# A change to a kernel

A Trainium2 kernel in raw Bass. Each change is traced through the code before it is run; then its result is given, and at the end why.

## The inputs

From the reference program:

~~~python
kernel_name = 'mk_adj_preln_d4_adj_r2_98d958'
~~~

The reference program's inputs, by name, type and shape:

~~~text
x: float32 [5120, 64]
adj: float32 [5120, 5120]
L0_gnn_W_u: float32 [64, 64]
L0_gnn_diag_u: float32 [2048]
L0_gnn_par_u: float32 [2]
L0_gnn_W_i: float32 [64, 64]
L0_gnn_diag_i: float32 [3072]
L0_gnn_par_i: float32 [2]
L0_gnn_ln_gamma: float32 [64]
L0_gnn_ln_beta: float32 [64]
L2_gnn_weights: float32 [4, 64, 64]
L2_gnn_bias: float32 [64]
L3_gnn_W: float32 [64, 64]
L3_gnn_b: float32 [64]
~~~

## The kernel

This version passes the check below. Parts that the changes do not touch are left out, as marked.

~~~python
import concourse.bass as bass
from concourse import mybir
from contextlib import ExitStack
import numpy as np
F32 = mybir.dt.float32
ALU = mybir.AluOpType
ACT = mybir.ActivationFunctionType
AX = mybir.AxisListType
P = 128
N = 5120
D = 64
U = 2048
B = 512
SUB = B // P
NB = N // B
NT = N // P
ROWS = NB // 2
CH = 2 * SUB
PAIR = 2 * B
COLS = NT // 2
PER_ROW = CH // 2
CHUNKS = 6
GW = CHUNKS * P
NG = -(-N // GW)
CHUNKS_LAST = NT - (NG - 1) * CHUNKS
TURN_BANKS = 4
TURN_EARLY = {3: (0, 6), 5: (1, 6), 8: (2, 2)}
BEGUN = 2
SUMS_WITHIN = {5: 0, 7: 1, 10: 2}
SUMS_AHEAD = 4
X_PARTS = [(0, 2), (2, 5), (5, 10)]
PASSES = 5
MOVED_BANK = 3
VECTOR_FROM, VECTOR_LAST = 2, 0
VECTOR_CHUNKS = 1
EARLY_SLOTS = 1
LATE_SLOTS = 4
SLOTS = EARLY_SLOTS + NB + LATE_SLOTS
KEPT = CHUNKS_LAST // 2
ONCE = SLOTS + KEPT
AT_START = [0] + list(range(EARLY_SLOTS + NB, SLOTS)) + [ONCE] + list(range(EARLY_SLOTS + NB - KEPT, EARLY_SLOTS + NB))
OPEN_BANKS = 5
EPS = 1e-5
SQ = 32
STAGE_WORDS = CHUNKS * PAIR
TILE_WORDS = 2 * PAIR
class Chain:
    def __init__(self, eng, sem):
        self.eng, self.sem, self.n = eng, sem, 0
    def step(self, ins):
        ins.then_inc(self.sem, 1)
        self.n += 1
        self.eng.wait_ge(self.sem, self.n)
LAG = [7, 7, 7, 12]
NORM, MAKE = 3, 4
WEIGH = {0: 7, 3: 5}
READY = [11, 4, 4, 8, None]
WEIGHED = (0, 3)
KEPT_FROM = 12
EARLY_FROM, EARLY_EVERY, EARLY_ROWS = 2, 2, 2
def kept_slot(m, j):
    return SLOTS + j if m == 0 else EARLY_SLOTS + (m - 1) * KEPT + j
class Plan:
    def __init__(self):
        self.tiles = []
        self.step_tile = []
        self.rows = []
        self.row_no, self.end_step, self.ended = {}, {}, {}
        self.duals_in = {}
        self.first_own, self.last_own, self.first_dual, self.last_dual = {}, {}, {}, {}
# ... lines 71 to 160 left out
        free = {b: (0, None) for b in range(OPEN_BANKS)}
# ... lines 162 to 171 left out
            free[b] = (until, group)
        self.loads, self.slot, self.load_no, self.slot_before = [], {}, {}, {}
        empty = [(i - len(AT_START), j, None) for i, j in enumerate(AT_START)]
        for n, (p, m, k, _) in enumerate(self.tiles):
            if p == 0 and k >= COLS - KEPT:
                self.slot[n] = kept_slot(m, k - (COLS - KEPT))
                if m >= 1:
                    empty.append((self.used_no(n), self.slot[n], n))
        loads_of = {}
        for n in range(len(self.tiles)):
            if n not in self.slot:
                place = min(empty, key=lambda x: x[0])
                empty.remove(place)
                _, j, self.slot_before[n] = place
                loads_of[j] = loads_of.get(j, 0) + 1
                self.slot[n], self.load_no[n] = j, loads_of[j]
                self.loads.append(n)
                if j != ONCE:
                    empty.append((self.used_no(n), j, n))
    def early_in_row(self, order, m, left, step, ready, covered):
        p, early, since, taken = PASSES - 1, {}, 0, set()
        if order.index(m) < EARLY_FROM:
            return early
        for after in range(left - 1, 0, -1):
            step, since = step + 1, since + 1
            some = [(row, k) for row in order[:EARLY_ROWS] for k in reversed(range(COLS))
                    if k // PER_ROW < row and k not in covered[p, row] and (row, k) not in taken
                    and ready.get((p, k // PER_ROW), 1 << 30) <= step]
            if some and since >= EARLY_EVERY and (m != order[-1] or after >= READY[p - 1]):
                early[after], step, since = some[0], step + 1, 0
                taken.add(some[0])
        return early
    def used_no(self, n):
        return self.dual_no[n] if n in self.dual_no else self.own_no[n]
    def row_at(self, step, delay, *passes):
        r = self.ended.get(step - delay)
        return [] if r is None or self.rows[r][0] not in passes else [r]
def gnn_stack(nc, x_d, adj_d, wu_d, du_d, pu_d, wi_d, di_d, pi_d, gam_d, bet_d, w2_d, b2_d, w3_d, b3_d, out_d):
    plan = Plan()
    ctx = ExitStack()
    with ctx:
        def sb(name, shape, dt=F32, stack=ctx):
            return stack.enter_context(nc.sbuf_tensor(name, shape, dt))
        def sem(name):
            return ctx.enter_context(nc.semaphore(name))
        adj_t = nc.dram_tensor("adj_t", (ROWS, P, NT * PAIR), F32, kind="Internal").ap()
        staged = sb("staged", [P, 2 * STAGE_WORDS])
        X = sb("X", [P, NT, D])
        E = sb("E", [P, NT, D])
# ... lines 221 to 250 left out
        S = [cen[1][:, i * SUB:(i + 1) * SUB, :] for i in range(2)]
        diag_rows = t_t[0:NT, 0:P]
        over_last = [sb(f"over_last{j}", [P, TILE_WORDS]) for j in range(NB)]
        over_wide = [sb(f"over_wide{j}", [P, TILE_WORDS]) for j in range(EARLY_SLOTS)]
        R = sb("R", [P, NT, D])
        C12 = sb("C12", [P, 2, NT, D])
        feat_t = sb("feat_t", [P, B])
        part = sb("part", [P, ROWS, B])
        over_staged = [staged[:, j * TILE_WORDS:(j + 1) * TILE_WORDS] for j in range(LATE_SLOTS)]
        y_sb = [staged[:, LATE_SLOTS * TILE_WORDS + i * B:LATE_SLOTS * TILE_WORDS + (i + 1) * B] for i in range(2)]
        c12_flat = C12[:, :, :, :].rearrange("p w t d -> p (w t d)")
        over_c12 = [c12_flat[:, j * TILE_WORDS:(j + 1) * TILE_WORDS] for j in range(KEPT)]
        over_y = staged[:, LATE_SLOTS * TILE_WORDS:(LATE_SLOTS + 1) * TILE_WORDS]
        whole = [w[:, :] for w in over_wide + over_last] + over_staged + over_c12 + [over_y]
        out_rows = sq
        C1, C2 = C12[:, 0], C12[:, 1]
        turned = [ctx.enter_context(nc.psum_tensor(f"turned{i}", [P, B], F32)) for i in range(TURN_BANKS)]
        acc = [ctx.enter_context(nc.psum_tensor(f"acc{i}", [P, B], F32)) for i in range(2)]
        t_acc = ctx.enter_context(nc.psum_tensor("t_acc", [P, B], F32))
        t_rows = ctx.enter_context(nc.psum_tensor("t_rows", [P, B], F32))
        aux = [t_acc, t_rows]
        aux_rows = [a[:, :].rearrange("p (a d) -> p a d", d=D) for a in aux]
        open_bank = [acc[1][:, :], acc[0][:, :]] + [turned[i][:, :] for i in range(OPEN_BANKS - 2)]
        weigh_bank = [turned[TURN_BANKS - 1], t_rows]
# ... lines 275 to 277 left out
        z_at = (LATE_SLOTS * TILE_WORDS + 2 * B, LATE_SLOTS * TILE_WORDS + 3 * B)
        z_sb = [staged[:, z:z + B] for z in z_at]
        raw_in = [sem(f"raw_in{s}") for s in range(NB)]
        whole_in = [sem(f"whole_in{s}") for s in range(len(whole))]
        stored = [sem(f"stored{s}") for s in range(2)]
        kept_stored = [sem(f"kept_stored{j}") for j in range(2)]
        early_in = sem("early_in")
        late_in = sem("late_in")
        weights_ready = sem("weights_ready")
        x_in = [sem(f"x_in{i}") for i in range(len(X_PARTS))]
        diag_in = sem("diag_in")
        diag_turned = sem("diag_turned")
        diag_ready = sem("diag_ready")
        made = sem("made")
        chunk_turned = sem("chunk_turned")
        chunk_copied = sem("chunk_copied")
        bank_moved = sem("bank_moved")
        vector_turned = sem("vector_turned")
        used = sem("used")
# ... lines 297 to 314 left out
        multiplied = sem("multiplied")
# ... lines 316 to 326 left out
        weigh_saved = sem("weigh_saved")
        x_ready = sem("x_ready")
        deg_ready = sem("deg_ready")
        dis_ready = sem("dis_ready")
        out_ready = sem("out_ready")
        out_stored = [sem(f"out_stored{i}") for i in range(2)]
        dve_step = sem("dve_step")
        pool_step = sem("pool_step")
        adj_v = adj_d.rearrange("(m a p) k -> p m a k", a=SUB, p=P)
        x_v = x_d.rearrange("(t p) d -> p t d", p=P)
        out_v = out_d.rearrange("(m a p) d -> p m a d", a=CH, p=P)
        FEATURES = [R, E, C2, C1, R]
        UNITS = 2 * ROWS
        END_V = 2 * ROWS + 4
        LN_START = [("start", m) for m in range(NB)]
        LN_H = []
        for m in range(ROWS + 1):
            LN_H += [("h", m)] * (m < ROWS) + [("x", m - 1)] * (m >= 1)
        LN_PASS = [(p, m) for p, m in plan.rows if p in WEIGHED]
        LN_NO = {x: i for i, x in enumerate(LN_START + LN_H + LN_PASS)}
        CENTRED_NO = {x: i for i, x in enumerate([x for x in LN_START + LN_H + LN_PASS if x[0] != "h"])}
        Y_READ_NO = {}
# ... lines 349 to 351 left out
        BY_TENSOR = [r for r, (p, m) in enumerate(plan.rows) if p == 3 or r + 1 == len(plan.rows)]
        BY_VECTOR = [r for r in range(len(plan.rows)) if r not in BY_TENSOR]
        def y_node(r):
            rows = y_rows_bank[:, :] if r in BY_TENSOR else z_sb[r % 2]
            return rows.rearrange("p (a d) -> p a d", d=D)
        def features_no(p, m):
            return m + 1 if p == 0 else ROWS + plan.row_no[p - 1, m] + 1
        def mult_no(r, batch=0):
            q = plan.weigh_no[r]
            return 2 * q + batch + 1 if q < ROWS else ROWS + q + 1
        def read_no(r, batch=0, half=0):
            q = plan.weigh_no[r]
            return 4 * q + 2 * batch + half + 1 if q < ROWS else 3 * ROWS + q + 1
        def wait_loaded(eng, n):
            if n in plan.load_no:
                eng.wait_ge(whole_in[plan.slot[n]], 16 * plan.load_no[n])
        def chunks(g):
            return CHUNKS_LAST if g == NG - 1 else CHUNKS
        def chunk_no(g, u, i):
            return g * (UNITS * CHUNKS) + u * chunks(g) + i
        def unit_no(g, u):
            return g * UNITS + u
        def raw_of(g, m):
            return raw_last[:, m] if g == NG - 1 else raw[:, m]
        def pair_no(g, m):
            return g * ROWS + m
        def staged_pair(g, m):
            i = pair_no(g, m) % 2
            return staged[:, i * STAGE_WORDS:(i + 1) * STAGE_WORDS]
        def turned_into(g, u):
            if g == NG - 1:
                return whole[kept_slot(u // 2, u % 2)]
            half = STAGE_WORDS // 2
            return staged_pair(g, u // 2)[:, u % 2 * half:(u % 2 + 1) * half]
        def stored_by(g, u):
            if g == NG - 1:
                return kept_stored[u % 2], 16 * (u // 2 + 1)
            p = pair_no(g, u // 2)
            return stored[p % 2], 16 * (p // 2 + 1)
        def by_vector(g, m):
            return m < VECTOR_LAST if g == NG - 1 else pair_no(g, m) >= VECTOR_FROM
        def banks(g, m):
            return range(2 * chunks(g) - 2 * VECTOR_CHUNKS * by_vector(g, m))
        def is_moved(g, m, j):
            return j == MOVED_BANK and 0 < pair_no(g, m) < (NG - 1) * ROWS and not by_vector(g, m)
        PAIRS = [(g, m) for g in range(NG) for m in range(ROWS)]
        TURNS = [(g, m, j) for g, m in PAIRS for j in banks(g, m)]
        TURN_NO = {x: n for n, x in enumerate(TURNS)}
        MOVED_NO = {x: n + 1 for n, x in enumerate(x for x in TURNS if is_moved(*x))}
        COPIED_NO = {x: n + 1 for n, x in enumerate(x for x in TURNS if not is_moved(*x))}
        VECTOR_NO = {x: n + 1 for n, x in enumerate(x for x in PAIRS if by_vector(*x))}
        def last_turn(g, m, u):
            return [j for j in banks(g, m) if u == 1 or j < chunks(g)][-1]
        def wait_turned(eng, g, m):
            eng.wait_ge(chunk_turned, TURN_NO[g, m, banks(g, m)[-1]] + 1)
            if by_vector(g, m):
                eng.wait_ge(vector_turned, VECTOR_NO[g, m])
        def wait_copied(eng, g, m, u=1):
            eng.wait_ge(chunk_copied, COPIED_NO[g, m, last_turn(g, m, u)])
            if (g, m, MOVED_BANK) in MOVED_NO:
                eng.wait_ge(bank_moved, MOVED_NO[g, m, MOVED_BANK])
            if u == 1 and by_vector(g, m):
                eng.wait_ge(vector_turned, VECTOR_NO[g, m])
        def wait_stage_free(eng, g, m):
            p = pair_no(g, m) - 2
            if g < NG - 1 and p >= 0:
                eng.wait_ge(stored[p % 2], 16 * (p // 2 + 1))
                eng.wait_ge(used, 2 * p + 2)
        def sums_of(g, i):
            ahead = [(0, SUMS_AHEAD + 2 * i + j) for j in range(2)] if g == 0 else []
            behind = [(g + 1, 2 * i - 2 + j) for j in range(2)] if i >= 1 else [(g, NB - 2 + j) for j in range(2)]
            return [x for x in ahead if x[1] < NB] + [x for x in behind if 0 < x[0] < NG]
        PAIR_SUMS = [x for g in range(NG) for i in range(ROWS) for x in sums_of(g, i)]
        ACT_SUMS = [x for x in PAIR_SUMS if 0 < x[0] < NG - 1 or x[0] == NG - 1 and x[1] % 2 == 1 and x[1] < NB - 2]
        SUMS = [(0, m) for m in range(SUMS_AHEAD)] + [x for x in PAIR_SUMS if x not in ACT_SUMS]
        SUM_NO = {x: i + 1 for i, x in enumerate(SUMS)}
        ACT_SUM_NO = {x: SUB * (i + 1) for i, x in enumerate(ACT_SUMS)}
        def wait_summed(eng, g, m):
            if (g, m) in SUM_NO:
                eng.wait_ge(deg_summed, SUM_NO[g, m])
            else:
                eng.wait_ge(act_summed, ACT_SUM_NO[g, m])
        def of(m):
            return slice(m * SUB, (m + 1) * SUB)
        def of_pair(m):
            return slice(m * CH, (m + 1) * CH)
        def over_features(v, n=CH):
            return v.unsqueeze(2).broadcast_to([P, n, D])
        def over_nodes(v, n=CH):
            return v[:, :].unsqueeze(1).broadcast_to([P, n, D])
        def every_other(v, batch, odd):
            return v[:, batch * SUB:(batch + 1) * SUB, :].rearrange("p (i e) d -> p i e d", e=2)[:, :, odd, :]
        def weigh_view(odd):
            return weigh_bank[odd][:, :].rearrange("p (i w d) -> p i w d", i=2, w=4)
        ego_turning = [acc[0][:, 0:SUB * D], t_rows[:, 0:SUB * D]]
        ego_product = acc[1][:, 0:SUB * D].rearrange("p (a d) -> p a d", d=D)
        N_STEPS = plan.steps
        TOTAL_UNITS = NG * UNITS
        block = ctx.enter_context(nc.Block())
        @block.sync
        def _(sp):
            def load_x(i):
                t = slice(X_PARTS[i][0] * SUB, X_PARTS[i][1] * SUB)
                sp.dma_start(X[:, t, :], x_v[:, t, :]).then_inc(x_in[i], 16)
            def load_first(m):
                sp.dma_start(raw[:, m], adj_v[:, m, :, 0:GW]).then_inc(raw_in[m], 16)
            load_x(0)
            sp.dma_start(diag_rows[0:U // P, :], du_d.rearrange("(t p) -> t p", p=P)).then_inc(diag_in, 16)
            sp.dma_start(diag_rows[U // P:NT, :], di_d.rearrange("(t p) -> t p", p=P)).then_inc(diag_in, 16)
            load_x(1)
            load_first(0)
            load_x(2)
            for m in range(1, NB):
                load_first(m)
            def store(g, m):
                wait_copied(sp, g, m)
                at = g * CHUNKS * PAIR
                sp.dma_start(adj_t[m, :, at:at + STAGE_WORDS], staged_pair(g, m)).then_inc(stored_by(g, 2 * m)[0], 16)
            def store_kept(u):
                wait_copied(sp, NG - 1, u // 2, u % 2)
                at = (NG - 1) * CHUNKS * PAIR + u % 2 * TILE_WORDS
                sp.dma_start(adj_t[u // 2, :, at:at + TILE_WORDS], turned_into(NG - 1, u)).then_inc(stored_by(NG - 1, u)[0], 16)
            def load_next(g, m):
                wait_turned(sp, g, m // 2)
                wait_summed(sp, g, m)
                src = adj_v[:, m, :, (g + 1) * GW:(g + 1) * GW + chunks(g + 1) * P]
                sp.dma_start(raw_of(g + 1, m), src).then_inc(raw_in[m], 16)
            def load_turned(n):
                p, m, k, dual = plan.tiles[n]
                j = plan.slot[n]
                sp.dma_start(whole[j], adj_t[m, :, k * TILE_WORDS:(k + 1) * TILE_WORDS]).then_inc(whole_in[j], 16)
            def first_load(n):
                p, m, k, dual = plan.tiles[n]
                g = (2 * k + 1) // CHUNKS
                for u in (2 * m, 2 * m + 1):
                    sp.wait_ge(*stored_by(g, u))
                load_turned(n)
            store(0, 0)
            load_next(0, 0)
            load_next(0, 1)
            for g in range(NG - 1):
                for i in range(ROWS):
                    after = (g, i + 1) if i + 1 < ROWS else (g + 1, 0)
                    if after[0] < NG - 1:
                        load_next(after[0], 2 * after[1])
                        store(*after)
                        load_next(after[0], 2 * after[1] + 1)
            first = iter(plan.loads[:len(AT_START)])
            first_load(next(first))
            sp.wait_ge(*stored_by(NG - 2, UNITS - 3))
            sp.wait_ge(used, unit_no(NG - 2, UNITS - 2))
            for _ in range(STAGE_WORDS // TILE_WORDS):
                first_load(next(first))
            store_kept(0)
            store_kept(1)
            sp.wait_ge(*stored_by(NG - 2, UNITS - 1))
            sp.wait_ge(used, unit_no(NG - 1, 0))
            for _ in range(LATE_SLOTS + 1 - STAGE_WORDS // TILE_WORDS):
                first_load(next(first))
            for u in range(2, UNITS):
                if u == UNITS - 1:
                    wait_turned(sp, NG - 1, u // 2)
                    wait_summed(sp, NG - 1, u)
                    for n in first:
                        first_load(n)
                store_kept(u)
            for u in range(UNITS - 2, UNITS):
                sp.wait_ge(*stored_by(NG - 1, u))
            sp.wait_ge(used, TOTAL_UNITS)
            for n in plan.loads[len(AT_START):]:
                sp.wait_ge(multiplied, plan.used_no(plan.slot_before[n]))
                load_turned(n)
        @block.tensor
        def _(pe):
            def multiply(v, t, tile, count, bank, start, stop):
                for c in range(count):
                    for h in range(2):
                        last = nc.tensor.matmul(bank[h * D:(h + 1) * D, :], v[:, t + c, :],
                                                tile[:, (2 * c + h) * B:(2 * c + h + 1) * B],
                                                start=start and c == 0, stop=stop and c == count - 1)
                return last
            def products_for_t(g, m):
                pe.wait_ge(raw_in[m], g * 16 + 16)
                columns = chunks(g) * P // 2
                for a in range(SUB):
                    for h in range(2):
                        last = nc.tensor.matmul(t_acc[h * D:(h + 1) * D, 0:columns], E[:, m * SUB + a, :],
                                                raw_of(g, m)[:, a, h * columns:(h + 1) * columns],
                                                start=(m == 0 and a == 0), stop=(m == NB - 1 and a == SUB - 1))
                if m == NB - 1:
                    last.then_inc(t_done, 1)
            def wait_bank(x):
                if x in MOVED_NO:
                    pe.wait_ge(bank_moved, MOVED_NO[x])
                else:
                    pe.wait_ge(chunk_copied, COPIED_NO[x])
            def turn_banks(g, m, some):
                for j in some:
                    n = TURN_NO[g, m, j]
                    if n >= TURN_BANKS:
                        wait_bank(TURNS[n - TURN_BANKS])
                    c, h = divmod(j, 2)
                    for a in range(SUB):
                        b, sub = divmod(2 * a + h, SUB)
                        last = nc.tensor.transpose(turned[n % TURN_BANKS][:, a * P:(a + 1) * P],
                                                   raw_of(g, 2 * m + b)[:, sub, c * P:(c + 1) * P], ident[:, :])
                    last.then_inc(chunk_turned, 1)
            def turn_unit(g, u, some):
                turn_banks(g, u // 2, [u % 2 * chunks(g) + i for i in some if u % 2 * chunks(g) + i in banks(g, u // 2)])
# ... lines 561 to 590 left out
            def turn_t(g):
                pe.wait_ge(t_copied, g + 1)
                for b in range(chunks(g) // 2):
                    last = nc.tensor.transpose(t_rows[:, b * P:(b + 1) * P], t_t[:, b * P:(b + 1) * P], ident[:, :])
                last.then_inc(t_turned, 1)
            def rows_of_h(m):
                pe.wait_ge(h_added, (NG - 1) * ROWS + m + 1)
                if m >= 2:
                    pe.wait_ge(squared, LN_NO["h", m - 2] + 1)
                for a in range(SUB):
                    last = nc.tensor.matmul(aux[m % 2][:, a * P:(a + 1) * P], h_acc[:, m, a * P:(a + 1) * P],
                                            centring[:, :], start=True, stop=True)
                last.then_inc(h_rows, 1)
            def product_for_h(g, u):
                pair = pair_no(g, u // 2)
                if u % 2 == 0 and pair >= 2:
                    pe.wait_ge(h_added, pair - 1)
                multiply(t_cur, u % 2 * (chunks(g) // 2), turned_into(g, u), chunks(g) // 2, acc[pair % 2],
                         u % 2 == 0, u % 2 == 1).then_inc(used, 1)
            def group(g):
                for i in range(ROWS):
                    after = (g, i + 1) if i + 1 < ROWS else (g + 1, 0)
                    begun = BEGUN if (g, i) == (0, 0) else 0
                    turn_banks(*after, range(begun, TURN_BANKS))
                    if i == 0:
                        turn_t(g)
                    turn_banks(*after, banks(*after)[TURN_BANKS:])
                    if i == 0:
                        pe.wait_ge(t_ready, g + 1)
                    wait_copied(pe, g, i)
                    for u in (2 * i, 2 * i + 1):
                        product_for_h(g, u)
                    for m in (2 * i, 2 * i + 1):
                        products_for_t(g + 1, m)
            def last_group():
                g = NG - 1
                for u in range(UNITS):
                    if u + 2 < UNITS:
                        turn_unit(g, u + 2, range(CHUNKS_LAST))
                    if u == 0:
                        turn_t(g)
                        pe.wait_ge(t_ready, g + 1)
                    if u >= 2 and u % 2 == 0:
                        rows_of_h(u // 2 - 1)
                    wait_copied(pe, NG - 1, u // 2, u % 2)
                    product_for_h(g, u)
# ... lines 637 to 640 left out
            def open_wait(group):
                before = plan.bank_before[group]
                if before and before[0] == "own":
                    pe.wait_ge(y_saved, plan.row_no[before[1:]] + 1)
                elif before:
                    pe.wait_ge(part_saved, plan.part_no[before[1:]] + 1)
# ... lines 647 to 713 left out
        def _(act):
            def square(row, v, out):
                if row[0] == "h":
                    act.wait_ge(h_rows, row[1] + 1)
                else:
                    act.wait_ge(centred, CENTRED_NO[row] + 1)
                nc.scalar.activation(out, v, ACT.Square).then_inc(squared, 1)
            def copy_ego(m):
                act.wait_ge(ego_turned, m + 1)
                if m >= 2:
                    act.wait_ge(ego_mult, m - 1)
                nc.scalar.activation(ego_t[m % 2], ego_turning[m % 2], ACT.Copy).then_inc(ego_copied, 1)
# ... lines 726 to 742 left out
            def copy_unit(g, u, some):
                copy_banks(g, u // 2, [u % 2 * chunks(g) + i for i in some if u % 2 * chunks(g) + i in banks(g, u // 2)])
# ... lines 745 to 765 left out
            def copy_t(g):
                act.wait_ge(t_done, g + 1)
                if g > 0:
                    act.wait_ge(t_turned, g)
                    act.wait_ge(act_summed, SUB * len([x for k in range(g) for i in range(ROWS) for x in sums_of(k, i) if x in ACT_SUM_NO]))
                columns = chunks(g) * P // 2
                nc.scalar.activation(t_t[:, 0:columns], t_acc[:, 0:columns], ACT.Copy).then_inc(t_copied, 1)
            def sum_rows(g, m):
                act.wait_ge(raw_in[m], g * 16 + 16)
                for a in range(SUB):
                    n = ACT_SUM_NO[g, m] - SUB + a
                    if n >= 2:
                        act.wait_ge(act_summed, n - 1)
                    nc.scalar.activation(passed[n % 2][:, 0:chunks(g) * P], raw_of(g, m)[:, a, :], ACT.Copy,
                                         accum_out=deg_part[:, m * SUB + a, g:g + 1]).then_inc(act_summed, 1)
            def take_t(g):
                act.wait_ge(t_turned, g + 1)
                if g > 0:
                    act.wait_ge(used, g * UNITS)
                half = chunks(g) // 2
                nc.scalar.activation(t_cur[:, 0:2 * half, :].rearrange("p (h b) d -> p b h d", h=2),
                                     t_rows[:, 0:half * P].rearrange("p (b h d) -> p b h d", b=half, h=2), ACT.Copy) \
                    .then_inc(t_ready, 1)
            def end_of_layer(v):
                m = (v - 2) // 2
                if v % 2 == 0 and 0 <= m < ROWS:
                    act.wait_ge(h_rows, m + 1)
                    nc.scalar.activation(E[:, of_pair(m), :], aux_rows[m % 2], ACT.Copy)
                    if m >= 2:
                        act.wait_ge(var_ready, LN_NO["h", m - 2] + 1)
                    square(("h", m), aux_rows[m % 2], sq[m % 2][:, :, :])
                m = (v - 4) // 2
                if v % 2 == 0 and 0 <= m < ROWS:
                    if m >= 2:
                        act.wait_ge(var_ready, LN_NO["x", m - 2] + 1)
                    square(("x", m), E[:, of_pair(m), :], cen[m % 2][:, :, :])
            def group(g):
                for i in range(ROWS):
                    after = (g, i + 1) if i + 1 < ROWS else (g + 1, 0)
                    begun = BEGUN if (g, i) == (0, 0) else 0
                    if i == 0:
                        copy_t(g)
                    copy_banks(*after, range(begun, TURN_BANKS))
                    if i == 0:
                        take_t(g)
                    copy_banks(*after, banks(*after)[TURN_BANKS:])
                    for x in sums_of(g, i):
                        if x in ACT_SUM_NO:
                            sum_rows(*x)
            def last_group():
                g = NG - 1
                for u in range(UNITS):
                    if u == 0:
                        copy_t(g)
                    if u + 2 < UNITS:
                        copy_unit(g, u + 2, range(CHUNKS_LAST))
                    if u == 0:
                        take_t(g)
                        act.wait_ge(*stored_by(NG - 2, UNITS - 1))
                    end_of_layer(u)
            act.wait_ge(e_ready, NB)
            for g in range(NG - 1):
                group(g)
            last_group()
            for s in range(N_STEPS):
                if UNITS + s <= END_V:
                    end_of_layer(UNITS + s)
                for p, m in plan.parts_in.get(s, []):
                    act.wait_ge(multiplied, plan.dual_no[plan.last_dual[p, m]])
                    act.wait_ge(y_saved, plan.row_no[p - 1, m] + 1)
                    nc.scalar.activation(part[:, m, :], open_bank[plan.bank["dual", p, m]], ACT.Copy).then_inc(part_saved, 1)
                for r in plan.row_at(s, NORM, *WEIGHED):
                    square(plan.rows[r], cen[r % 2][:, :, :], sq[r % 2][:, :, :])
                for r in [r for p in WEIGHED for r in plan.row_at(s, WEIGH[p], p)]:
# ... lines 840 to 851 left out
                            rows = C12[:, :, m * CH + batch * SUB:m * CH + (batch + 1) * SUB, :] \
                                .rearrange("p w (i e) d -> p w i e d", e=2)
                            nc.scalar.activation(rows[:, :, :, odd, :],
                                                 weigh_view(odd)[:, :, 1:3, :].rearrange("p i w d -> p w i d"), ACT.Copy) \
                                .then_inc(weigh_saved, 1)
                for r in plan.row_at(s, 4, 4):
                    p, m = plan.rows[r]
                    act.wait_ge(out_ready, m + 1)
                    act.dma_start(out_v[:, m], out_rows[m % 2][:, :, :]).then_inc(out_stored[m % 2], 16)
            for i in range(2):
                act.wait_ge(out_stored[i], 16 * len(range(i, ROWS, 2)))
        @block.vector
        def _(dve):
            chain = Chain(dve, dve_step)
            stt = nc.vector.scalar_tensor_tensor
            def centre(row, v, t, out):
                n = t.stop - t.start
                chain.step(nc.vector.tensor_reduce(total[:, t], v, AX.X, ALU.add))
                stt(out, over_features(total[:, t], n), -1.0 / D, v, ALU.mult, ALU.add).then_inc(centred, 1)
            def variance(row, squares, t):
                dve.wait_ge(squared, LN_NO[row] + 1)
                chain.step(nc.vector.tensor_reduce(rstd[:, t], squares, AX.X, ALU.add))
                nc.vector.tensor_scalar(rstd[:, t], rstd[:, t], 1.0 / D, EPS, ALU.mult, ALU.add).then_inc(var_ready, 1)
            def relu_norm(row, c, t, out):
                dve.wait_ge(pow_ready, LN_NO[row] + 1)
                return stt(out, c, 0.0, over_features(rstd[:, t], t.stop - t.start), ALU.max, ALU.mult)
            def sum_rows(g, m):
                dve.wait_ge(raw_in[m], g * 16 + 16)
                nc.vector.tensor_reduce(deg_part[:, of(m), g], raw_of(g, m), AX.X, ALU.add).then_inc(deg_summed, 1)
            for i in range(NB + 4):
                for j, (first, _) in enumerate(X_PARTS):
# ... lines 883 to 909 left out
            def add_h(g, m):
                pair = g * ROWS + m
                dve.wait_ge(used, 2 * pair + 2)
                if g == 0:
                    if m == 0:
                        dve.wait_ge(res_added, 1)
                    ins = nc.vector.tensor_copy(h_acc[:, m, :], acc[pair % 2][:, :])
                else:
                    if m == 0:
                        dve.wait_ge(h_added, g * ROWS)
                    ins = nc.vector.tensor_tensor(h_acc[:, m, :], acc[pair % 2][:, :], h_acc[:, m, :], ALU.add)
                ins.then_inc(h_added, 1)
            def end_of_layer(v):
                m = (v - 2) // 2
                if v % 2 == 0 and 0 <= m < ROWS:
                    variance(("h", m), sq[m % 2][:, :, :], of_pair(m))
                m = (v - 4) // 2
                if v % 2 == 0 and 0 <= m < ROWS:
                    variance(("x", m), cen[m % 2][:, :, :], of_pair(m))
                m = (v - 6) // 2
                if v % 2 == 0 and 0 <= m < ROWS:
                    relu_norm(("x", m), E[:, of_pair(m), :], of_pair(m), R[:, of_pair(m), :]).then_inc(rows_ready, 1)
                m = (v - 3) // 2
                if v % 2 == 1 and 0 <= m < ROWS:
                    dve.wait_ge(x_ready, m + 1)
                    centre(("x", m), X[:, of_pair(m), :], of_pair(m), E[:, of_pair(m), :])
            def move_bank(g, m):
                x = (g, m, MOVED_BANK)
                if x in MOVED_NO:
                    u, i = divmod(MOVED_BANK, chunks(g))
                    dve.wait_ge(chunk_turned, TURN_NO[x] + 1)
                    wait_stage_free(dve, g, m)
                    nc.vector.tensor_copy(turned_into(g, 2 * m + u)[:, i * B:(i + 1) * B],
                                          turned[TURN_NO[x] % TURN_BANKS][:, :]).then_inc(bank_moved, 1)
            def turn_chunk(g, m):
                if by_vector(g, m):
# ... lines 946 to 957 left out
                    for q in range(4):
                        for b in range(4):
                            last = nc.vector.transpose(dst[b * SQ:(b + 1) * SQ, :, :, q * SQ:(q + 1) * SQ],
                                                       src[q * SQ:(q + 1) * SQ, :, :, c * P + b * SQ:c * P + (b + 1) * SQ])
                    last.then_inc(vector_turned, 1)
            def group(g):
                for i in range(ROWS):
                    after = (g, i + 1) if i + 1 < ROWS else (g + 1, 0)
                    move_bank(*after)
                    turn_chunk(*after)
                    for x in sums_of(g, i):
                        if x in SUM_NO:
                            sum_rows(*x)
                    add_h(g, i)
            def last_group():
                g = NG - 1
                for u in range(UNITS):
                    if u % 2 == 1:
                        add_h(g, u // 2)
                    if u == 0:
                        for x in sums_of(g, 0):
                            sum_rows(*x)
                    end_of_layer(u)
# ... lines 981 to 983 left out
            last_group()
            dve.wait_ge(deg_summed, len(SUMS))
            dve.wait_ge(act_summed, SUB * len(ACT_SUMS))
            nc.vector.tensor_reduce(dis[:, :], deg_part[:, :, :], AX.X, ALU.add).then_inc(deg_ready, 1)
            def turn_squares(r):
                src = y_sb[r % 2].rearrange("p (a b n) -> p a b n", b=4, n=SQ)
                dst = z_sb[r % 2].rearrange("p (a h e c) -> p a h e c", h=2, e=2, c=SQ)
                for h in range(2):
                    for e in range(2):
                        q = 2 * h + e
                        for b in range(4):
                            last = nc.vector.transpose(dst[b * SQ:(b + 1) * SQ, :, h, e, :],
                                                       src[q * SQ:(q + 1) * SQ, :, b, :])
                last.then_inc(y_squares, 1)
            for s in range(N_STEPS):
                if UNITS + s <= END_V:
                    end_of_layer(UNITS + s)
                for batch in (1, 0):
                    for r in plan.row_at(s, WEIGH[0] + 1 + batch, 0):
                        p, m = plan.rows[r]
                        dve.wait_ge(feat_mult, mult_no(r, batch))
                        e, x = E[:, of_pair(m), :], X[:, of_pair(m), :]
                        for half, odd in enumerate((0, 1)):
                            if half == 1:
# ... lines 1008 to 1011 left out
                            v = every_other(x, batch, odd)
                            nc.vector.tensor_tensor(v, weigh_view(odd)[:, :, 0, :], v, ALU.add).then_inc(mult_read, 1)
                        dve.wait_ge(mult_read, read_no(r, batch, 1))
                for r in plan.row_at(s, WEIGH[3] + 1, 3):
                    p, m = plan.rows[r]
                    dve.wait_ge(feat_mult, mult_no(r))
                    f = R[:, of_pair(m), :]
                    nc.vector.tensor_tensor(f, weighed, over_nodes(b3), ALU.add).then_inc(mult_read, 1)
                    dve.wait_ge(mult_read, read_no(r))
                    dve.wait_ge(dis_ready, 1)
                    nc.vector.tensor_tensor(f, f, over_features(dis[:, of_pair(m)]), ALU.mult).then_inc(rows_ready, 1)
                for r in plan.row_at(s, MAKE, *WEIGHED):
                    p, m = plan.rows[r]
# ... lines 1025 to 1030 left out
                for r in plan.row_at(s, 2, *range(PASSES)):
# ... lines 1032 to 1038 left out
                    if p in WEIGHED:
                        nc.vector.tensor_tensor(x, node, x, ALU.add).then_inc(y_read, 1)
                        dve.wait_ge(y_read, Y_READ_NO[r])
                        centre((p, m), x, of_pair(m), cen[r % 2][:, :, :])
# ... lines 1043 to 1051 left out
                    else:
                        o = cen[r % 2][:, :, :]
                        nc.vector.tensor_tensor(o, node, R[:, of_pair(m), :], ALU.add).then_inc(y_read, 1)
                        dve.wait_ge(y_read, Y_READ_NO[r])
                        chain.step(stt(o, o, 0.0, over_features(dis[:, of_pair(m)]), ALU.max, ALU.mult))
                        if m >= 2:
                            dve.wait_ge(out_stored[m % 2], 16 * (m // 2))
                        nc.vector.tensor_tensor(out_rows[m % 2][:, :, :], o, x, ALU.add).then_inc(out_ready, 1)
                for r in plan.row_at(s, 1, *range(PASSES)):
                    p, m = plan.rows[r]
                    dve.wait_ge(multiplied, plan.own_no[plan.last_own[p, m]])
                    if r - 2 in BY_TENSOR:
                        dve.wait_ge(y_rows, BY_TENSOR.index(r - 2) + 1)
                    bank = open_bank[plan.bank["own", p, m]]
                    if (p, m) in plan.part_no:
                        dve.wait_ge(part_saved, plan.part_no[p, m] + 1)
                        ins = nc.vector.tensor_tensor(y_sb[r % 2], bank, part[:, m, :], ALU.add)
                    else:
                        ins = nc.vector.tensor_copy(y_sb[r % 2], bank)
                    ins.then_inc(y_saved, 1)
                    if r in BY_VECTOR:
                        dve.wait_ge(y_saved, r + 1)
                        turn_squares(r)
        @block.gpsimd
        def _(pool):
            op = nc.gpsimd
            chain = Chain(pool, pool_step)
            chain.step(op.memset(ident[:, :], 0.0))
            op.affine_select(out=ident[:, :], in_=ident[:, :], compare_op=ALU.not_equal, fill=1.0, base=0,
                             pattern=[[-1, P]], channel_multiplier=1).then_inc(made, 1)
            chain.step(op.memset(w3[:, :], 0.0))
            op.memset(w_in[:, :, :], 0.0).then_inc(made, 1)
            chain.step(op.memset(minus_half[:, :], -0.5))
            chain.step(op.memset(centring[:, :], 0.0))
            chain.step(op.memset(centring[0:D, 0:D], -1.0 / D))
            chain.step(op.memset(centring[D:2 * D, D:2 * D], -1.0 / D))
            pool.wait_ge(made, 2)
            op.tensor_tensor(centring[:, :], centring[:, :], ident[:, :], ALU.add).then_inc(made, 1)
            def raise_variances(rows, t):
                for row in rows:
                    pool.wait_ge(var_ready, LN_NO[row] + 1)
                    v = rstd[:, t(row[1])]
                    op.tensor_tensor(v, v, minus_half[:, t(0)], ALU.pow).then_inc(pow_ready, 1)
            raise_variances(LN_START, of)
            pool.wait_ge(e_ready, NB)
            op.tensor_tensor(X[:, :, :], X[:, :, :], R0, ALU.add).then_inc(res_added, 1)
            pool.wait_ge(res_added, 1)
            pool.wait_ge(late_in, 16 * 8)
            chain.step(op.tensor_tensor(X[:, :, :], X[:, :, :], bet[:, :].unsqueeze(1).broadcast_to([P, NT, D]), ALU.add))
            op.tensor_tensor(w0123[:, 0:2, :], w0123[:, 0:2, :], w0123[:, 2:4, :], ALU.subtract).then_inc(weights_ready, 1)
            for row in LN_H:
                raise_variances([row], of_pair)
                if row[0] == "h":
                    m = row[1]
                    e, x = E[:, of_pair(m), :], X[:, of_pair(m), :]
                    pool.wait_ge(pow_ready, LN_NO[row] + 1)
                    chain.step(op.tensor_tensor(e, e, over_features(rstd[:, of_pair(m)]), ALU.mult))
                    chain.step(op.tensor_tensor(e, e, over_nodes(gam), ALU.mult))
                    op.tensor_tensor(x, x, e, ALU.add).then_inc(x_ready, 1)
            pool.wait_ge(deg_ready, 1)
            chain.step(op.tensor_scalar(dis[:, :], dis[:, :], 1.0, None, ALU.add))
            chain.step(op.tensor_scalar(diag[:, :], dis[:, :], 0.0, None, ALU.is_equal))
            chain.step(op.tensor_tensor(dis[:, :], dis[:, :], diag[:, :], ALU.add))
            chain.step(op.tensor_tensor(dis[:, :], dis[:, :], minus_half[:, :], ALU.pow))
            chain.step(op.tensor_scalar(diag[:, :], diag[:, :], -1.0, 1.0, ALU.mult, ALU.add))
            op.tensor_tensor(dis[:, :], dis[:, :], diag[:, :], ALU.mult).then_inc(dis_ready, 1)
            raise_variances(LN_PASS, of_pair)
_INS = ['x', 'adj', 'L0_gnn_W_u', 'L0_gnn_diag_u', 'L0_gnn_par_u', 'L0_gnn_W_i', 'L0_gnn_diag_i', 'L0_gnn_par_i',
        'L0_gnn_ln_gamma', 'L0_gnn_ln_beta', 'L2_gnn_weights', 'L2_gnn_bias', 'L3_gnn_W', 'L3_gnn_b']
def kernel(**inputs):
# ... lines 1122 to 1127 left out
    for name in _INS:
        a = _np.ascontiguousarray(inputs[name])
        arrays[f"in_{name}_dram"] = a
        args.append(nc.dram_tensor(f"in_{name}_dram", a.shape, _mybir.dt.from_np(a.dtype), kind="ExternalInput").ap())
    out = nc.dram_tensor("out_dram", (N, D), _mybir.dt.float32, kind="ExternalOutput").ap()
# ... lines 1133 to 1136 left out
~~~

## The check

Each version is built for the chip and then run in the instruction-level simulator with its race detector on. The run must end, and the outputs must be finite and agree with the reference within bounds. A version can fail by a data race, a semaphore race, a deadlock, NaN or inf, wrong values, a read of memory that it has not written, or a refusal by the build. The simulator fills memory that was never written with NaN and refuses most reads of bytes that still belong to an earlier tile.

## Change 1, to the kernel above

~~~diff
--- before.py
+++ after.py
@@ -38,7 +38,7 @@
 SLOTS = EARLY_SLOTS + NB + LATE_SLOTS
 KEPT = CHUNKS_LAST // 2
 ONCE = SLOTS + KEPT
-AT_START = [0] + list(range(EARLY_SLOTS + NB, SLOTS)) + [ONCE] + list(range(EARLY_SLOTS + NB - KEPT, EARLY_SLOTS + NB))
+AT_START = list(range(EARLY_SLOTS + NB, SLOTS)) + [ONCE] + list(range(EARLY_SLOTS + NB - KEPT, EARLY_SLOTS + NB))
 OPEN_BANKS = 5
 EPS = 1e-5
 SQ = 32
@@ -58,6 +58,11 @@
 WEIGHED = (0, 3)
 KEPT_FROM = 12
 EARLY_FROM, EARLY_EVERY, EARLY_ROWS = 2, 2, 2
+UNSTORED = [(2, 2), (4, 5), (3, 8), (4, 11), (3, 14), (4, 17)]
+ROOM_WORDS = CH * P
+QUARTERS = 4
+QUARTERS_A_STEP = 2
+ROOM_LANDS, ROOM_AHEAD = 3, 6
 def kept_slot(m, j):
     return SLOTS + j if m == 0 else EARLY_SLOTS + (m - 1) * KEPT + j
 class Plan:
@@ -178,16 +183,45 @@
                 if m >= 1:
                     empty.append((self.used_no(n), self.slot[n], n))
         loads_of = {}
+        self.turned_no, raws = {}, []
         for n in range(len(self.tiles)):
             if n not in self.slot:
                 place = min(empty, key=lambda x: x[0])
                 empty.remove(place)
                 _, j, self.slot_before[n] = place
-                loads_of[j] = loads_of.get(j, 0) + 1
-                self.slot[n], self.load_no[n] = j, loads_of[j]
-                self.loads.append(n)
+                self.slot[n] = j
+                if self.tiles[n][1:3] in UNSTORED:
+                    raws.append(n)
+                    self.turned_no[n] = 2 * len(raws)
+                else:
+                    loads_of[j] = loads_of.get(j, 0) + 1
+                    self.load_no[n] = loads_of[j]
+                    self.loads.append(n)
                 if j != ONCE:
                     empty.append((self.used_no(n), j, n))
+        self.place_turning(raws)
+    def place_turning(self, raws):
+        step_of = {}
+        for s, n in enumerate(self.step_tile):
+            for x in [n] * (n is not None) + self.duals_in.get(s, []):
+                step_of.setdefault(x, []).append(s)
+        row_ends = {s + i for s in self.ended for i in (1, 2, 3)}
+        self.rooms_in, self.quarters_in, ends = {}, {}, []
+        for n in raws:
+            free = step_of[self.slot_before[n]][-1]
+            for c in range(2):
+                asked = max([free - ROOM_AHEAD] + [x + 1 for x in ends[-2:-1]])
+                self.rooms_in.setdefault(asked, []).append((n, c))
+                s = max([asked + ROOM_LANDS, free + 1] + ends[-1:])
+                q = 0
+                while q < QUARTERS:
+                    if s not in row_ends and len(self.quarters_in.get(s, [])) < QUARTERS_A_STEP:
+                        self.quarters_in.setdefault(s, []).append((n, c, q))
+                        q += 1
+                    else:
+                        s += 1
+                ends.append(s)
+            assert ends[-1] + 2 <= step_of[n][0], (self.tiles[n], ends[-1], step_of[n])
     def early_in_row(self, order, m, left, step, ready, covered):
         p, early, since, taken = PASSES - 1, {}, 0, set()
         if order.index(m) < EARLY_FROM:
@@ -262,6 +296,7 @@
         over_c12 = [c12_flat[:, j * TILE_WORDS:(j + 1) * TILE_WORDS] for j in range(KEPT)]
         over_y = staged[:, LATE_SLOTS * TILE_WORDS:(LATE_SLOTS + 1) * TILE_WORDS]
         whole = [w[:, :] for w in over_wide + over_last] + over_staged + over_c12 + [over_y]
+        rooms = [over_wide[0][:, c * ROOM_WORDS:(c + 1) * ROOM_WORDS] for c in range(2)]
         out_rows = sq
         C1, C2 = C12[:, 0], C12[:, 1]
         turned = [ctx.enter_context(nc.psum_tensor(f"turned{i}", [P, B], F32)) for i in range(TURN_BANKS)]
@@ -284,6 +319,8 @@
         early_in = sem("early_in")
         late_in = sem("late_in")
         weights_ready = sem("weights_ready")
+        room_in = [sem(f"room_in{c}") for c in range(2)]
+        room_turned = sem("room_turned")
         x_in = [sem(f"x_in{i}") for i in range(len(X_PARTS))]
         diag_in = sem("diag_in")
         diag_turned = sem("diag_turned")
@@ -333,6 +370,7 @@
         dve_step = sem("dve_step")
         pool_step = sem("pool_step")
         adj_v = adj_d.rearrange("(m a p) k -> p m a k", a=SUB, p=P)
+        pair_v = adj_d.rearrange("(m r p) k -> p m r k", r=CH, p=P)
         x_v = x_d.rearrange("(t p) d -> p t d", p=P)
         out_v = out_d.rearrange("(m a p) d -> p m a d", a=CH, p=P)
         FEATURES = [R, E, C2, C1, R]
@@ -363,7 +401,9 @@
             q = plan.weigh_no[r]
             return 4 * q + 2 * batch + half + 1 if q < ROWS else 3 * ROWS + q + 1
         def wait_loaded(eng, n):
-            if n in plan.load_no:
+            if n in plan.turned_no:
+                eng.wait_ge(room_turned, plan.turned_no[n])
+            elif n in plan.load_no:
                 eng.wait_ge(whole_in[plan.slot[n]], 16 * plan.load_no[n])
         def chunks(g):
             return CHUNKS_LAST if g == NG - 1 else CHUNKS
@@ -464,9 +504,15 @@
             for m in range(1, NB):
                 load_first(m)
             def store(g, m):
-                wait_copied(sp, g, m)
-                at = g * CHUNKS * PAIR
-                sp.dma_start(adj_t[m, :, at:at + STAGE_WORDS], staged_pair(g, m)).then_inc(stored_by(g, 2 * m)[0], 16)
+                at, words = g * CHUNKS * PAIR, STAGE_WORDS
+                if (m, (g + 1) * CHUNKS // 2 - 1) in UNSTORED:
+                    words = STAGE_WORDS - TILE_WORDS
+                    sp.wait_ge(chunk_copied, COPIED_NO[g, m, words // B - 1])
+                    if (g, m, MOVED_BANK) in MOVED_NO:
+                        sp.wait_ge(bank_moved, MOVED_NO[g, m, MOVED_BANK])
+                else:
+                    wait_copied(sp, g, m)
+                sp.dma_start(adj_t[m, :, at:at + words], staged_pair(g, m)[:, 0:words]).then_inc(stored_by(g, 2 * m)[0], 16)
             def store_kept(u):
                 wait_copied(sp, NG - 1, u // 2, u % 2)
                 at = (NG - 1) * CHUNKS * PAIR + u % 2 * TILE_WORDS
@@ -497,7 +543,6 @@
                         store(*after)
                         load_next(after[0], 2 * after[1] + 1)
             first = iter(plan.loads[:len(AT_START)])
-            first_load(next(first))
             sp.wait_ge(*stored_by(NG - 2, UNITS - 3))
             sp.wait_ge(used, unit_no(NG - 2, UNITS - 2))
             for _ in range(STAGE_WORDS // TILE_WORDS):
@@ -827,6 +872,13 @@
             for g in range(NG - 1):
                 group(g)
             last_group()
+            def load_room(n, c):
+                p, m, k, dual = plan.tiles[n]
+                job = plan.turned_no[n] - 2 + c
+                if job >= 2:
+                    act.wait_ge(room_turned, job - 1)
+                at = k * 2 * P + c * P
+                act.dma_start(rooms[c].rearrange("p (r k) -> p r k", k=P), pair_v[:, m, :, at:at + P]).then_inc(room_in[c], 16)
             for s in range(N_STEPS):
                 if UNITS + s <= END_V:
                     end_of_layer(UNITS + s)
@@ -858,6 +910,8 @@
                     p, m = plan.rows[r]
                     act.wait_ge(out_ready, m + 1)
                     act.dma_start(out_v[:, m], out_rows[m % 2][:, :, :]).then_inc(out_stored[m % 2], 16)
+                for n, c in plan.rooms_in.get(s, []):
+                    load_room(n, c)
             for i in range(2):
                 act.wait_ge(out_stored[i], 16 * len(range(i, ROWS, 2)))
         @block.vector
@@ -995,6 +1049,18 @@
                             last = nc.vector.transpose(dst[b * SQ:(b + 1) * SQ, :, h, e, :],
                                                        src[q * SQ:(q + 1) * SQ, :, b, :])
                 last.then_inc(y_squares, 1)
+            def turn_room(n, c, q):
+                if q == 0:
+                    dve.wait_ge(room_in[c], 8 * plan.turned_no[n])
+                    if c == 0:
+                        dve.wait_ge(multiplied, plan.used_no(plan.slot_before[n]))
+                src = rooms[c].rearrange("p (a h k) -> p h a k", h=2, k=P)
+                dst = whole[plan.slot[n]][:, c * PAIR:(c + 1) * PAIR].rearrange("p (h a n) -> p h a n", h=2, a=SUB)
+                for b in range(4):
+                    last = nc.vector.transpose(dst[b * SQ:(b + 1) * SQ, :, :, q * SQ:(q + 1) * SQ],
+                                               src[q * SQ:(q + 1) * SQ, :, :, b * SQ:(b + 1) * SQ])
+                if q == QUARTERS - 1:
+                    last.then_inc(room_turned, 1)
             for s in range(N_STEPS):
                 if UNITS + s <= END_V:
                     end_of_layer(UNITS + s)
@@ -1072,6 +1138,8 @@
                     if r in BY_VECTOR:
                         dve.wait_ge(y_saved, r + 1)
                         turn_squares(r)
+                for n, c, q in plan.quarters_in.get(s, []):
+                    turn_room(n, c, q)
         @block.gpsimd
         def _(pool):
             op = nc.gpsimd
~~~

### Trace

1. The diff in order.
- `AT_START` loses slot 0 and keeps 11..14, 17, 9, 10.
- New constants: `UNSTORED` (six (m, k)), `ROOM_WORDS` = 8*128 = 1024, four quarters, two a step.
- `Plan`: tiles in `UNSTORED` get `turned_no` instead of `load_no`; `place_turning` makes `rooms_in` and `quarters_in`.
- `rooms` are two halves of `over_wide[0]`, which is `whole[0]`; semaphores `room_in[0..1]`, `room_turned`; view `pair_v`.
- `wait_loaded` gets a `room_turned` branch.
- `store` is shortened for pairs whose last tile is in `UNSTORED`; one `first_load` goes.
- ACT gains `load_room`; DVE gains `turn_room`.

2. Is slot 0 still used as a tile? `kept_slot` gives 15, 16 for m = 0 and `1 + (m-1)*2 + j` = 1..8 otherwise. `empty` starts from `AT_START` and gets back only slots once held. Nothing yields 0. The rooms occupy words 0..1023 and 1024..2047 of a 2048-word tensor, so they fit and do not meet.

3. Do the initial loads still line up? `loads[:7]` go to 11, 12, 13, 14, 17, 9, 10 by the negative keys. Sync issues 6144/2048 = 3 after the stage-0 wait, then 4+1-3 = 2 (14 and 17), then the remaining two. The removed call was the one for slot 0. Its `stored_by` waits are not needed by others: pair 28 and pair 29 are both waited at their final counts, 16*15 on each `stored`, so later `load_turned` calls still follow every store.
This needs no `UNSTORED` tile among the first seven. Otherwise `slot_before` is None and `step_of[None]` raises an error. The order of tiles is in the left-out part of `__init__`, so it is not settled by what is printed.

4. Does the shortened store leave needed bytes out? The condition k = (g+1)*3 - 1 matches k = 2, 5, 8, 11, 14, 17 for g = 0..5, exactly the listed k. `words` = 4096 = banks 0..7 of the stage, because bank j sits at j*512. The left-out 2048 words are banks 8..11, the third tile of the group. For (2, 2): pair 2, `by_vector` true, PE banks are 0..9, so `COPIED_NO[g, m, 7]` exists. Banks 10 and 11, the DVE chunk, lie beyond the stored words, so dropping `vector_turned` costs nothing. `MOVED_NO` holds only pair 1, which is not shortened. Every appearance not in a kept slot with those (m, k) is sent to `raws`, in any pass, so the unwritten DRAM is not loaded; k <= 17 keeps them clear of kept tiles at 18, 19.

5. Can a stage be overwritten too soon now that its tail is outside the store? `wait_stage_free` also asks `used >= 2p+2`, and PE increments `used` after `wait_copied`, which includes `vector_turned`. At the end, pair 29 = (5, 4) is shortened to words 6144..10239, the bytes of slots 14 and 17; sync waits for that store and `used >= 60`. ACT itself passed `used >= 60` in `take_t(6)`. The copies' own waits in `copy_banks` and `turn_chunk` are left out. The new store narrows only its own reads, so the tail stays ordered by `used`.

6. Is room memory free when ACT first writes it? The name suggests `over_wide` lies over the wide raw buffer; the raw buffer's allocation is left out. Job 0 and job 1 have no semaphore wait. By program order ACT has finished `last_group`, where `take_t(6)` waited `t_turned >= 7` and `used >= 60`. PE's transposes and products of groups 0..5 precede these. DVE's chunk reads are covered because PE waited `vector_turned`. ACT's sums of groups 1..5 are covered by `copy_t`'s `act_summed` wait, and DVE's group-0 sums come long before through reloads of the buffer. The readers seen are all finished.

7. Room counts. For the first raw tile `turned_no` = 2: DVE waits `room_in[c] >= 16`. For the sixth it is 12: 96 = 6*16. Each load of a room waits `room_turned >= job-1`; job 2 waits 1 (job 0 turned), job 11 waits 10 (job 9). So one DMA is in flight per semaphore; the Trainium skill's DMA page warns that sharing one between flights makes partial counts meaningless, and that cannot happen here. PE waits `room_turned >= turned_no`, reached after both halves.

8. Is the turning order the counted order? `s` starts at no less than `ends[-1]`, so the quarters are appended as jobs in sequence. The increment is on the fourth transpose of quarter 3. Earlier quarters are earlier DVE instructions; the skill's tensor page calls the ACT and DVE queues strict FIFO, and the skill's vector page says the next op is drained behind the previous one, though it denies that as a same-engine read-after-write fence. Here no DVE op reads those results; the consumers wait on the last one's completion.

9. Does the destination get reused safely? `c == 0, q == 0` waits `multiplied` at the previous tile's last use, and c = 1 follows on DVE. Sync's next load of the slot waits `multiplied` for n itself. Skipping n in `loads_of` keeps `whole_in` counts equal to real DMAs.

10. Values. PE's version reads row block r = 2a+h into bank 2c+h, position a. The room holds r as `(a h)`; the destination is `(h a n)` at c*1024. Block (b, q) moves columns b*32.. of partitions q*32.. to partitions b*32.., columns q*32... `at = k*256 + c*128` is global chunk 2k+c. All agree. Operands are [32, 2, 4, 32] fp32 in SBUF, one input, the form of the existing vector turning.

11. Could steps wait in a ring? ACT at `asked` waits for a turning that ended at a step before `asked`; DVE turns at `asked+3` or later and at `free+1` or later; PE needs n at least two steps after, by the assert. Every edge points to an earlier step. One hole: if `free - 6` is negative, ACT never issues that load and DVE stops. The first reused slots belong to the earliest tiles, but about 17 slots are filled first and the row order is unseen. The list looks tuned to avoid it, but the printed lines neither show nor exclude it.

12. Weighing: the riskiest new access is ACT's DMA into `rooms` over old raw bytes, closed by `act.wait_ge(used, g * UNITS)` in `take_t` and, on reuse, by `act.wait_ge(room_turned, job - 1)`. Left over are the schedule's unseen early steps, which could give a build error or a hang. No fault follows from printed lines, so the forecast is a pass.

Verdict before the run: it passes the check (chance of passing: 77 in 100).

### Result

The version passed the check. It also gave the right result on a Trainium2 chip.

## Why change 1 passed

A near version deadlocked:

~~~text
DeadlockException: Deadlock detected!
simulate(): machine quiescent with 16 timeline(s) still parked — deadlock:
  Core 0: DVE is stuck at I-9528 (EventSemaphore, just before kernel.py:1060): room_in0 (Sem135) is 0 and must b
~~~

From that version to this one:

~~~diff
--- before.py
+++ after.py
@@ -911,8 +911,8 @@
                     act.wait_ge(out_ready, m + 1)
                     act.dma_start(out_v[:, m], out_rows[m % 2][:, :, :]).then_inc(out_stored[m % 2], 16)
+                for n, c in plan.rooms_in.get(s, []):
+                    load_room(n, c)
             for i in range(2):
                 act.wait_ge(out_stored[i], 16 * len(range(i, ROWS, 2)))
-                for n, c in plan.rooms_in.get(s, []):
-                    load_room(n, c)
         @block.vector
         def _(dve):
~~~

It holds because each room load is issued by ACT inside the step loop, before anything ACT later waits on can need it: `for n, c in plan.rooms_in.get(s, []): load_room(n, c)` stands at the end of the `for s in range(N_STEPS)` body. DVE's `dve.wait_ge(room_in[c], 8 * plan.turned_no[n])` sits at a later step, since `s = max([asked + ROOM_LANDS, free + 1] + ends[-1:])`, and PE needs the tile at least two steps later still, by the `assert`. So every dependence points to an earlier step.

The near version puts the same two lines in `for i in range(2):` after the loop. There ACT issues no load while it walks the steps, and `s` is left at its last value. The message shows DVE stuck with `room_in0` at 0: no load of room 0 had landed. By `ROOM_LANDS` and the `assert`, every `asked` lies at least five steps before a tile's first use, so `plan.rooms_in` has no entry for the last step and those lines issue nothing even when ACT reaches them. The loads are never issued, and DVE's wait cannot end; where PE and ACT are parked the message does not say.

The rule, that a DMA another engine awaits must be issued, and before any wait of the issuing engine which depends on that data, comes from the code, and the message, with `room_in0` at 0, fits it. The chip result given covers only the passing version.

The trace in hindsight. The forecast was right. Step 11 decided it: it ordered load, turning and use by step. Its doubt about a negative `asked`, and step 3's about an `UNSTORED` tile among the first seven loads, rested on left-out lines of `__init__`; the pass settles both. Step 6 inferred the alias of `over_wide` from its name, with the raw buffer's allocation left out; step 5 left `copy_banks` and `turn_chunk` open.

Recounted and sound: seven `AT_START` entries, 3 + 2 + 2 loads, `words` 4096, and a count of 12 with 96 = 6*16 on each room at the sixth turned tile. Step 7 stops at that tile, but `UNSTORED` names six (m, k), and each can recur in later passes, so the number of jobs is not settled by the printed lines; the same counts hold for any further tile.

Step 2's "Nothing yields 0" holds: the slots are 1 to 8, 15, 16 and the `AT_START` ones.

To carry over. When a change adds a DMA on one engine's queue that another engine awaits, check that the issue stands in program order before any wait of the issuing engine which depends on that data, including which loop body holds it.
